# A change to a kernel

A Trainium2 kernel in raw Bass. Each change is traced through the code before it is run; then its result is given, and at the end why.

## The inputs

From the reference program:

~~~python
kernel_name = 'mk_flamingo_gated_d1_seqx_r4_1186a5'
~~~

The reference program's inputs, by name, type and shape:

~~~text
x: float32 [32, 256, 256]
ctx_2048: float32 [32, 77, 512]
g_xattn: float32 [1]
g_ffn: float32 [1]
L0_xattn_Wq: float32 [256, 1024]
L0_xattn_Wkv: float32 [512, 2048]
L0_xattn_null_kv: float32 [2, 64]
L0_xattn_Wout: float32 [1024, 256]
L0_xattn_ln_scale: float32 [256]
L0_xattn_ln_bias: float32 [256]
L0_ffn_Wr: float32 [256, 32]
L0_ffn_br: float32 [32]
L0_ffn_Wg_s: float32 [256, 128]
L0_ffn_bg_s: float32 [128]
L0_ffn_Wu_s: float32 [256, 128]
L0_ffn_bu_s: float32 [128]
L0_ffn_Wd_s: float32 [128, 256]
L0_ffn_bd_s: float32 [256]
L0_ffn_Wg: float32 [32, 256, 128]
L0_ffn_bg: float32 [32, 128]
L0_ffn_Wu: float32 [32, 256, 128]
L0_ffn_bu: float32 [32, 128]
L0_ffn_Wd: float32 [32, 128, 256]
L0_ffn_bd: float32 [32, 256]
~~~

## The kernel

This version passes the check below. Parts that the changes do not touch are left out, as marked.

~~~python
from collections import namedtuple
from contextlib import ExitStack
import concourse.bass as bass
from concourse import mybir
F32 = mybir.dt.float32
F32R = mybir.dt.float32r
I32 = mybir.dt.int32
U32 = mybir.dt.uint32
ACT = mybir.ActivationFunctionType
ALU = mybir.AluOpType
AX = mybir.AxisListType
P = 128
B, N, D = 32, 256, 256
M, CTX = 77, 512
J = M + 1
HEADS, DH = 16, 64
INNER = HEADS * DH
# ... lines 18 to 20 left out
DC, CC = D // P, CTX // P
T = B * N
SCALE = DH ** -0.5
LN_EPS, OUT_EPS = 1e-5, 1e-6
ROUTED, TOPK = 32, 8
I = 128
# ... lines 27 to 29 left out
PAGE = 512
# ... lines 31 to 35 left out
DENSE = T // PAGE
BATCHES = PAGE // N
ROUNDS = DENSE + OPENED
DEPTH = 4
XT = 3
# ... lines 41 to 57 left out
RING = ["X", "N2", "Oa", "T0a", "Ob", "T1a", "L", "Q0", "T1b", "Q1", "PV0a", "PV0b", "R", "T2a", "T3a", "Q2", "T3b", "Q3",
# ... lines 59 to 62 left out
EVICTED = [n for n in RING if n[0] not in "OLR"]
UNITS = 2 * TT
REST = J - DH
BUFFERS = 3
# ... lines 67 to 82 left out
def nth(names, name, b):
    return (b + 1) * len(names) + (names.index(name) + 1)
# ... lines 85 to 101 left out
def context_phase(nc, ctx, dram, ident, wq, wo, x_rows, norm):
    def sb(name, shape, dt=F32):
        return ctx.enter_context(nc.sbuf_tensor(name, shape, dt))
    def sem(name):
        return ctx.enter_context(nc.semaphore(name))
    wkv = [sb(f"wkv_{s}", [P, CC, 2 * INNER], F32R) for s in "hl"]
    stage = [sb(f"stage{i}", [P, PIECE]) for i in range(STAGES)]
    rows = sb("ctx_rows", [P, CTILES, CTX])
    ctxT = [sb(f"ctxT_{s}", [P, CC, CROWS], F32R) for s in "hl"]
    keys = [[sb(f"keys{i}_{s}", [P, CBATCHES, KPART, 2 * J], F32R) for s in "hl"] for i in range(KSLOTS)]
# ... lines 112 to 147 left out
    def at(names, name, g):
# ... lines 149 to 154 left out
    with nc.Block() as block:
        @block.sync
        def _(sp):
# ... lines 158 to 180 left out
            def step(g):
                for name in CRING:
                    if not made_in(name, g):
                        continue
                    if name[0] == "K" and int(name[2]) % KPART == KPART - 1:
                        i, unit = int(name[1]), key_unit(name, g)
                        first = int(name[2]) // KPART * KPART * 2 * J
                        sp.wait_ge(lo, at(CRING, name, g))
# ... lines 189 to 195 left out
                    elif name[0] == "V" and name[2] == "1":
                        unit = value_unit(name, g)
                        sp.wait_ge(lo, at(CRING, name, g))
# ... lines 199 to 202 left out
                    elif name[0] == "C":
                        t = int(name[1])
                        ahead = 1 if name == "C4" else 2
                        if g + ahead < CGROUPS:
                            sp.wait_ge(full, at(CRING, name, g))
# ... lines 208 to 218 left out
        def _(pool):
# ... lines 220 to 237 left out
        def _(act):
            skip, signal = counted(CRING, hi)
            def split_high(i):
                _, dst, factor = pieces[i]
                act.wait_ge(w_loaded[i % STAGES], 16 * (i // STAGES + 1))
                act.activation(dst[0], staged(i), ACT.Copy, scale=factor).then_inc(w_hi, 1)
            def step(g):
                for name in CRING:
# ... lines 246 to 248 left out
                    act.wait_ge(full, at(CRING, name, g))
# ... lines 250 to 286 left out
        def _(dve):
# ... lines 288 to 300 left out
            def split_low(i):
                _, dst, factor = pieces[i]
                dve.wait_ge(w_hi, i + 1)
                dve.scalar_tensor_tensor(out=dst[1], in0=staged(i), scalar=factor, in1=dst[0].bitcast(F32),
                                         op0=ALU.mult, op1=ALU.subtract).then_inc(w_lo, 1)
            def step(g):
                for name in CRING:
# ... lines 308 to 311 left out
                    dve.wait_ge(hi, at(CRING, name, g))
# ... lines 313 to 351 left out
        def _(pe):
            skip, signal = counted(CRING, full)
            def free(name, g):
                i, step = CRING.index(name) - CBANK, g
                while True:
# ... lines 357 to 360 left out
                    if i < len(CRING) and made_in(CRING[i], step):
                        pe.wait_ge(lo, at(CRING, CRING[i], step))
                        return
                    i -= CBANK
            def step(g):
                for name in CRING:
# ... lines 367 to 377 left out
                    elif name[0] == "K":
                        if name[2] == "0":
                            pe.wait_ge(lo, at(CRING, "C4", g) if i else at(CRING, "C3", g - 1))
# ... lines 381 to 386 left out
                    else:
                        if name == "V00" and g == 0:
                            pe.wait_ge(w_lo, 2 * CC)
                        col = INNER + int(name[2]) * 512
# ... lines 391 to 397 left out
def weight_views(w):
    return (w[:, 0:DC * I].rearrange("p (c i) -> p c i", c=DC), w[:, DC * I:2 * DC * I].rearrange("p (c i) -> p c i", c=DC),
            w[:, 2 * DC * I:EW])
def attention_phase(nc, ctx, across, dram, stores, ident, wq, wo, opened_by, rows, kept_index, ahead, norm):
    def sb(name, shape, dt=F32):
        return ctx.enter_context(nc.sbuf_tensor(name, shape, dt))
    def sem(name):
        return across.enter_context(nc.semaphore(name))
# ... lines 406 to 412 left out
    outT = [sb(f"outT_{s}", [P, PAIRS, N], F32R) for s in "hl"]
# ... lines 414 to 422 left out
    rstd = [None, *(sb(f"rstd{i}", [P, TT]) for i in (1, 2))]
    shift = [None, *(sb(f"shift{i}", [P, TT]) for i in (1, 2))]
# ... lines 425 to 430 stand in the diff
    shared = sb("shared", [P, EW])
    bias_rows = sb("bias_rows", [3 * ROUTED, D])
    shared_row = sb("shared_row", [1, D])
    shared_row_split = [sb(f"shared_row_{s}", [1, D], F32R) for s in "hl"]
    before = sb("before", [P, P], F32R)
# ... lines 436 to 467 left out
    xnT = [sb(f"xnT_{s}", [P, DC, N], F32R) for s in "hl"]
    kT = [sb(f"kT_{s}", [P, PAIRS, 2 * J], F32R) for s in "hl"]
    v_main = [sb(f"v_main{i}", [P, 2, PAIRS, P], F32R) for i in range(2)]
    v_rest = [sb(f"v_rest{i}", [P, 2, 2, HP, P], F32R) for i in range(2)]
    qT = [sb(f"qT_{s}", [P, PAIRS, N], F32R) for s in "hl"]
    exps = [sb(f"exps{i}", [P, PAIRS, J]) for i in range(2)]
    probs = [sb(f"probs{i}", [P, PAIRS * J]) for i in range(2)]
    pT = [sb(f"pT_{s}", [P, HP + 1, N], F32R) for s in "hl"]
# ... lines 476 to 483 left out
    x1_stored, weights_stored, scattered, x2_stored = stores.x1, stores.weights, stores.scattered, stores.x2
    x2_ahead, shared_row_ready, stack_placed = stores.x2_ahead, stores.shared_split, stores.stack_placed
# ... lines 486 to 489 left out
    ring_full, ring_hi, ring_lo = sem("ring_full"), sem("ring_hi"), sem("ring_lo")
    sim_full, max_done, exp_done = sem("sim_full"), sem("max_done"), sem("exp_done")
    inv_done, probs_ready = sem("inv_done"), sem("probs_ready")
# ... lines 493 to 502 stand in the diff
    def rest_values(batch, part, half, pair):
        return v_rest[batch % 2][0:PAIRS * REST, part, half, pair, :]
# ... lines 505 to 512 left out
    def destination(name, b):
        ps = bank(name, b)
        by_two = ps[:, :].rearrange("p (c n) -> p c n", c=2)
        if name in ("X", "N2"):
            return by_two, [t[:, :, :] for t in (xnT if name == "X" else x2T)]
        if name in ("T1b", "T3b"):
            return ps[0:PAIRS * REST, 0:N], [t[0:PAIRS * REST, HP, :] for t in pT]
        if name[0] == "T":
            tt = int(name[1]) % 2
            return ps[:, :].rearrange("p (h n) -> p h n", h=4), [t[:, 0:HP, tt * P:(tt + 1) * P] for t in pT]
        if name[0] == "Q":
            q = 2 * int(name[1])
            return by_two, [t[:, q:q + 2, :] for t in qT]
        q = HP * int(name[2]) + 2 * "ab".index(name[3])
        return by_two, [t[:, q:q + 2, :] for t in outT]
    def sync(sp, dense):
        def load_keys(batch):
            for part, name in zip(kT, ("keys_h", "keys_l")):
                sp.dma_start(part[:, :, :].rearrange("p q j -> p (q j)").bitcast(F32), dram[name][batch]).then_inc(keys_loaded, 16)
# ... lines 532 to 544 left out
        def fill_pages(b, i):
# ... lines 546 to 552 left out
            first = (FLIGHT * fills_by(b - 1) + i * pages) * PAGE
            sp.dma_start(dram["pages"][first:first + pages * PAGE, :].rearrange("(a p q) f -> p a q f", p=P, q=PQ),
# ... lines 555 to 563 left out
        def load_ahead():
            for dst, name in zip(weight_views(shared), ("Wg_s", "Wu_s", "Wd_s")):
# ... lines 566 to 570 left out
            with nc.allow_non_contiguous_dma(reason="two columns of 128 elements"):
                for i, name in enumerate(("bg_s", "bu_s")):
                    sp.dma_start(ahead["shared_bias"][:, i:i + 1], dram[name].unsqueeze(1)).then_inc(ahead_loaded, 16)
        def place_shared_row():
            sp.wait_ge(shared_row_ready, 1)
            sp.wait_ge(stack_cleared, 1)
            for i, part in enumerate(shared_row_split):
                sp.dma_start(ahead["bias_stack"][3 * ROUTED + i:3 * ROUTED + i + 1, :].bitcast(F32), part[:, :].bitcast(F32)).then_inc(stack_placed, 16)
        def step(b, par, h):
            if b == B - 2:
# ... lines 581 to 590 stand in the diff
            if 0 <= b <= B - 1:
                if b > 0:
                    sp.wait_ge(biased, b)
                sp.dma_start(x_res[:, :, :], x_tiles[b]).then_inc(res_loaded, 16)
            fill_pages(b, 0)
            if -1 <= b <= B - 2:
                if b == -1:
                    sp.wait_ge(zeroed, 1)
                elif b >= 1:
                    sp.wait_ge(ring_full, nth(RING, "PV1b", b - 1))
# ... lines 601 to 607 left out
                                     null_rows[:, :, :, :].rearrange("p s f d -> p (s f) d").bitcast(F32)).then_inc(null_placed, 16)
            fill_pages(b, 1)
            if 0 <= b <= B - 2:
# ... lines 611 to 619 stand in the diff
                next(dense)
                place_shared_row()
            if 1 <= b <= B:
                sp.wait_ge(summed, b)
                sp.dma_start(x1_tiles[b - 1], x1[1 - par][:, :, :]).then_inc(x1_stored[1 - par], 16)
            fill_pages(b, 3)
            if b == B:
                next(dense)
            if b == B + 1:
                next(dense)
                next(dense)
# ... lines 631 to 633 left out
            if b == B:
                next(dense)
        iterations(step)
        for _ in dense:
            pass
    def gpsimd(pool, dense):
# ... lines 640 to 669 left out
        def scatter(b, picks):
            batch = b - 3
            for k in picks:
                at = batch * TT * TOPK + k
                pool.indirect_dma_start(dram["pages"], bass.IndirectOffsetOnAxis(ap=kept_index[:, at:at + 1].bitcast(U32), axis=0),
                                        buffer(batch)[:, k // TOPK, :], None).then_inc(scattered[batch % BUFFERS], 16)
        def step(b, par, h):
            scatters = 3 <= b < B
            if 1 <= b <= B:
# ... lines 679 to 684 left out
                pool.tensor_tensor(x1[1 - par][:, :, :], x_res[:, :, :], bias_row[:, :].unsqueeze(1).broadcast_to([P, TT, D]),
                                   ALU.add).then_inc(biased, 1)
# ... lines 687 to 697 left out
            if 1 <= b <= B:
                pool.wait_ge(applied[1], b)
                pool.tensor_tensor(z[:, :, :], z[:, :, :], scale_row[:, :].unsqueeze(1).broadcast_to([P, TT, D]),
                                   ALU.mult).then_inc(scaled, 1)
                pool.wait_ge(scaled, b)
                pool.tensor_tensor(x1[1 - par][:, :, :], x1[1 - par][:, :, :], z[:, :, :], ALU.add).then_inc(summed, 1)
# ... lines 704 to 726 left out
        for _ in dense:
            pass
    def scalar(act, dense):
        skip, signal = counted(EVICTED, ring_hi)
        def prepare():
# ... lines 732 to 734 left out
            act.activation(router_w[:, :, 0, :], router[:, :, :], ACT.Copy).then_inc(router_hi, 1)
# ... lines 736 to 744 left out
                last.then_inc(exp_done, 1)
        def high(name, b):
# ... lines 747 to 756 stand in the diff
            act.wait_ge(stack_cleared, 1)
            act.activation(ahead["bias_stack"][0:3 * ROUTED, :], bias_rows[:, :], ACT.Copy).then_inc(shared_hi, 1)
            act.activation(shared_row_split[0][:, :], shared_row[:, :], ACT.Copy).then_inc(shared_hi, 1)
# ... lines 760 to 764 left out
        def apply_x(batch):
# ... lines 766 to 769 left out
            for t in range(TT):
                at = batch * TT + t
                last = act.activation(xn[:, t, :], x_in[:, t, :] if batch else rows[0][:, t, 0:D], ACT.Identity,
                                      bias=norm["shift"][:, at:at + 1], scale=norm["rstd"][:, at:at + 1])
            last.then_inc(applied[0], 1)
        def step(b, par, h):
            here = 0 <= b <= B - 1
            if b == -2:
                act.wait_ge(null_loaded, 16)
                act.activation(null_rows[:, 0, :, :], null_v[:, :].unsqueeze(1).broadcast_to([1, 2, DH]), ACT.Copy).then_inc(null_hi, 1)
            if b == 0:
                prepare()
            if -1 <= b <= B - 2:
                if b >= 0:
                    act.wait_ge(ring_full, nth(RING, "X", b - 1))
                apply_x(b + 1)
            if here:
                exp(0, b)
# ... lines 788 to 793 stand in the diff
                    split_shared()
                if name == "N2" and b == B + 1:
                    next(dense)
                    next(dense)
                if name == "N2" and here:
# ... lines 799 to 804 stand in the diff
                    act.wait_ge(route_made, routed("logits", b))
                    act.activation(exp_logits[:, :, :], logits[:, :, :], ACT.Exp, scale=-1.0).then_inc(exp_logits_done, 1)
                if name == "Q1" and 1 <= b <= B:
                    act.wait_ge(ring_full, nth(RING, "Ob", b))
                    if b >= 2:
                        act.wait_ge(summed, b - 1)
                    apply(1, z, lambda t: bank("Ob", b)[:, t * D:(t + 1) * D], b - 1)
                if name == "Q1" and b == B:
                    next(dense)
                    next(dense)
# ... lines 815 to 818 left out
                if name == "Q3" and b == B:
                    next(dense)
        iterations(step)
        for _ in dense:
            pass
    def vector(dve, dense):
        skip, signal = counted(EVICTED, ring_lo)
        def prepare():
# ... lines 827 to 830 left out
            dve.tensor_tensor(router_w[:, :, 1, :], router[:, :, :], router_w[:, :, 0, :].bitcast(F32), ALU.subtract).then_inc(router_lo, 1)
# ... lines 832 to 835 left out
        def normalise(u, b):
# ... lines 837 to 840 left out
            if n >= 2:
                before_b, before_u = divmod(n - 2, UNITS)
                dve.wait_ge(ring_full, nth(RING, "T1b" if before_u < 2 else "T3b", before_b))
# ... lines 844 to 864 left out
        def route(gap, b, par, h):
            if gap == "logits":
                dve.wait_ge(ring_full, nth(RING, "L", b))
# ... lines 868 to 895 left out
            elif gap == "placed":
                if b == 2:
                    dve.wait_ge(routing_set, 8)
                dve.wait_ge(ring_full, nth(RING, "R", b))
# ... lines 900 to 914 left out
            elif gap == "moved":
                made_by("page", b)
                dve.scalar_tensor_tensor(out=moved[:, :], in0=page[par][:, :], scalar=float(PAGE), in1=page_end[:, :],
                                         op0=ALU.mult, op1=ALU.subtract).then_inc(route_made, 1)
# ... lines 919 to 949 left out
        def low(name, b):
            if not runs(name, b):
                return skip()
            dve.wait_ge(ring_hi, nth(EVICTED, name, b))
            src, dst = destination(name, b)
            signal(dve.tensor_tensor(dst[1], src, dst[0].bitcast(F32), ALU.subtract))
        def split_shared():
            dve.wait_ge(ahead_loaded, 144)
            down = shared[:, 2 * DC * I:EW]
# ... lines 959 to 961 left out
            dve.tensor_tensor(ahead["shared_split"][1][:, :], shared[:, :],
                              ahead["shared_split"][0][:, :].bitcast(F32), ALU.subtract)
            low_rows = slice(2 * ROUTED, 3 * ROUTED)
            dve.tensor_tensor(ahead["bias_stack"][low_rows, :], bias_rows[low_rows, :],
                              ahead["bias_stack"][low_rows, :].bitcast(F32), ALU.subtract)
            dve.tensor_tensor(shared_row_split[1][:, :], shared_row[:, :], shared_row_split[0][:, :].bitcast(F32),
                              ALU.subtract).then_inc(shared_row_ready, 1)
        def step(b, par, h):
            here, routes = 0 <= b <= B - 1, 2 <= b <= B + 1
            if b == -1:
                dve.wait_ge(null_hi, 1)
                dve.tensor_tensor(null_rows[:, 1, :, :], null_v[:, :].unsqueeze(1).broadcast_to([1, 2, DH]),
                                  null_rows[:, 0, :, :].bitcast(F32), ALU.subtract).then_inc(null_lo, 1)
            if b == 0:
                prepare()
            if here:
                maximum(0, b)
                maximum(1, b)
                normalise(0, b)
# ... lines 981 to 986 stand in the diff
                    split_shared()
                    next(dense)
                if name == "N2" and b == B + 1:
                    next(dense)
                if name == "T3b" and 1 <= b <= B:
                    dve.wait_ge(summed, b)
                    statistics(2, lambda t: x1[1 - par][:, t, :], b - 1)
                if name == "T0a" and 1 <= b <= B:
                    dve.wait_ge(ring_full, nth(RING, "Ob", b))
                    statistics(1, lambda t: bank("Ob", b)[:, t * D:(t + 1) * D], b - 1)
                if name in ROUTE_AFTER and routes:
                    for part in ROUTE_AFTER[name]:
                        route(part, b, par, h)
                if (name == "T1a" and b >= B) or (name in ("T3a", "PV1b") and b == B):
                    next(dense)
                if name == "T1b" and here:
                    normalise(2, b)
                if name == "Q1" and here:
                    normalise(3, b)
        iterations(step)
        for _ in dense:
            pass
    def tensor(pe, dense):
        skip, signal = counted(RING, ring_full)
        def similarity(u, b):
            n = UNITS * b + u
            pe.wait_ge(ring_lo, nth(EVICTED, "Q3", b - 1))
# ... lines 1014 to 1022 left out
        def accumulate(out, products):
            for k, (left, right) in enumerate(products):
                last = split_product(pe, out, left, right, start=k == 0, stop=k == len(products) - 1)
            return last
        def free(name, b):
            i, at = RING.index(name) - 1, b
            while at >= -1:
                if i < 0:
                    i, at = i + len(RING), at - 1
                elif bank_of(RING[i], at) == bank_of(name, b) and runs(RING[i], at):
                    held = RING[i]
                    if held[0] == "O":
                        pe.wait_ge(applied[1], at)
                    elif held == "L":
                        pe.wait_ge(route_made, routed("logits", at))
                    elif held == "R":
# ... lines 1039 to 1044 stand in the diff
        def output(name, b, par, h):
            if not runs(name, b):
                return skip()
# ... lines 1048 to 1050 left out
            if name == "X":
                pe.wait_ge(applied[0], b + 2)
                for c in range(DC):
                    for t in range(TT):
                        last = pe.transpose(ps[:, c * N + t * P:c * N + (t + 1) * P], xn[:, t, c * P:(c + 1) * P], ident[:, :])
# ... lines 1056 to 1060 left out
            elif name[0] == "T":
# ... lines 1062 to 1065 left out
            elif name[0] == "Q":
                pe.wait_ge(ring_lo, nth(EVICTED, "X", b))
                for i in range(2):
                    col = (2 * int(name[1]) + i) * P
                    last = accumulate(ps[:, i * N:(i + 1) * N],
                                      [([w[:, c, col:col + P] for w in wq], [t[:, c, :] for t in xnT]) for c in range(DC)])
            elif name[0] == "P":
# ... lines 1073 to 1076 left out
                pe.wait_ge(ring_lo, nth(EVICTED, f"T{2 * half + 1}b", b))
                for i in range(2):
                    pair = 2 * "ab".index(name[3]) + i
                    last = accumulate(ps[:, i * N:(i + 1) * N],
                                      [([main_values(b, part, HP * half + pair) for part in range(2)], [t[:, pair, :] for t in pT]),
                                       ([rest_values(b, part, half, pair) for part in range(2)], [t[0:PAIRS * REST, HP, :] for t in pT])])
            elif name[0] == "O":
                pe.wait_ge(ring_lo, nth(EVICTED, "PV1b", b - 1))
# ... lines 1085 to 1087 left out
            elif name == "L":
                if b == 2:
                    pe.wait_ge(router_lo, 1)
                pe.wait_ge(ring_lo, nth(EVICTED, "N2", b))
                for t in range(TT):
# ... lines 1093 to 1096 left out
                    for c in range(DC):
                        last = pe.matmul(out[:, 0:ROUTED], x2T[1][:, c, t * P:(t + 1) * P], router_w[:, c, 0, :],
                                         start=False, stop=c == DC - 1)
# ... lines 1100 to 1108 left out
            else:
                pe.wait_ge(applied[2], b - 1)
                for c in range(DC):
                    for t in range(TT):
                        last = pe.transpose(ps[:, c * N + t * P:c * N + (t + 1) * P], buffer(b - 2)[:, t, c * P:(c + 1) * P], ident[:, :])
            signal(last)
        def step(b, par, h):
            here = 0 <= b <= B - 1
            if here:
                similarity(0, b)
                similarity(1, b)
            for name in RING if b >= -1 else ():
                output(name, b, par, h)
                if name == "Oa" and here:
                    similarity(2, b)
                    similarity(3, b)
                if name == "L" and b == B:
                    next(dense)
                    pe.wait_ge(route_made, routed("logits", b))
                    next(dense)
                if name == "R" and b == B:
                    next(dense)
                    next(dense)
                if name in ("N2", "L") and b == B + 1:
                    next(dense)
        iterations(step)
# ... lines 1135 to 1142 stand in the diff
    def sem(name):
        return across.enter_context(nc.semaphore(name))
    shared_split, bias_stack, shared_bias = ahead["shared_split"], ahead["bias_stack"], ahead["shared_bias"]
    xin = [sb(f"xin{i}", [P, PQ, ROW]) for i in range(DEPTH)]
    w_raw = [sb(f"w_raw{i}", [P, PACKED]) for i in range(DEPTH)]
    w_split = [[sb(f"w{i}_{s}", [P, EW], F32R) for s in "hl"] for i in range(DEPTH)]
# ... lines 1149 to 1153 left out
    page_no = sb("page_no", [P, 2])
    owner_sum = sb("owner_sum", [P, 2])
    owner_wide = sb("owner_wide", [P, 2, P])
# ... lines 1157 to 1165 stand in the diff
    hid = [[sb(f"hid{i}_{s}", [P, PAGE], F32R) for s in "hl"] for i in range(2)]
    y = [sb(f"y{i}", [P, PQ, D]) for i in range(DEPTH)]
    parts = [sb("parts0", [P, TOPK + 1, D]), sb("parts1", [P, TOPK + 1, D]), late_parts, sb("parts3", [P, TOPK + 1, D])]
    row_weight = [sb(f"row_weight{i}", [P, PQ]) for i in range(DEPTH)]
    gu = [[ctx.enter_context(nc.psum_tensor(f"{n}{i}", [P, PAGE], F32)) for n in ("gate_ps", "up_ps")] for i in range(2)]
    yps = ctx.enter_context(nc.psum_tensor("yps", [P, PQ, D], F32))
    xps = ctx.enter_context(nc.psum_tensor("xps", [P, DC, PAGE], F32))
    table_set, owner_found, owner_spread, owner_full, owner_ready = (
        sem(n) for n in ("table_set", "owner_found", "owner_spread", "owner_full", "owner_ready"))
# ... lines 1175 to 1178 left out
    weights_loaded = [sem(f"weights_loaded{i}") for i in range(DEPTH)]
    w_loaded = [sem(f"w2_loaded{i}") for i in range(DEPTH)]
    xT_loaded = [sem(f"xT_loaded{i}") for i in range(XT)]
# ... lines 1182 to 1193 stand in the diff
    result_rows = dram["results"].rearrange("(n p q) d -> n p q d", q=PQ, p=P)
    dense_tiles = dram["dense"].rearrange("(n q p) d -> n p q d", q=PQ, p=P)
    dense_rows = dram["dense"].rearrange("(b t p) d -> b t p d", t=TT, p=P)
    out_tiles = dram["out"].rearrange("b (t p) d -> b t p d", t=TT, p=P)
    first_turn = DENSE // DEPTH
# ... lines 1199 to 1201 left out
    def opened_pages(batch):
        return ROUTED - 1 + (batch + 1) * N * TOPK // PAGE
# ... lines 1204 to 1217 left out
    def rounds(step, first=0):
        for n in range(first, ROUNDS):
            turn, s = n // DEPTH, n % DEPTH
            step(turn, s, turn - LAG if turn >= LAG else None)
            yield
# ... lines 1223 to 1225 left out
        return TT * (batch % 2) + t
    def x1_rows(s):
        return parts[s // 2][:, PQ * (s % 2):PQ * (s % 2 + 1), :]
# ... lines 1229 to 1238 stand in the diff
            for batch in range(BATCHES * n, BATCHES * (n + 1)):
                sp.wait_ge(stores.weights[batch % BUFFERS], 16 * (batch // BUFFERS + 1))
            sp.dma_start(weights[n % DEPTH][:, :, 0:ROUTED], weight_tiles[n]).then_inc(weights_loaded[n % DEPTH], 16)
        def load(turn, s):
            n = number(turn, s)
            j = page_of(turn, s)
            if not is_first_page(turn):
                sp.wait_ge(row_ready, j - DEPTH + 1)
                sp.wait_ge(x_full, DC * (n - DEPTH + 1))
# ... lines 1248 to 1252 left out
        def load_x1(n):
# ... lines 1254 to 1256 left out
            for batch in range(BATCHES * n, BATCHES * (n + 1)):
                sp.wait_ge(stores.x1[batch % 2], 16 * (batch // 2 + 1))
            sp.dma_start(x1_rows(s), x1_tiles[n]).then_inc(x1_loaded[s], 16)
        def store(turn, s):
# ... lines 1261 to 1264 left out
            else:
                sp.wait_ge(act_out, n - DENSE + 1)
# ... lines 1267 to 1274 left out
        def step(turn, s, batch=None):
# ... lines 1276 to 1280 left out
            if exists(turn, s, 3) and n + 3 >= DENSE:
                if n + 3 == DENSE:
                    sp.wait_ge(owner_ready, 2)
                    for i in range(BUFFERS):
                        sp.wait_ge(stores.scattered[i], 16 * TT * TOPK * len(range(i, B, BUFFERS)))
# ... lines 1286 to 1320 left out
    def gpsimd(pool):
        pool.iota(expert_no[:, :], [[1, ROUTED]], base=0, channel_multiplier=0, allow_small_or_imprecise_dtypes=True).then_inc(table_set, 1)
        pool.iota(page_no[:, :], [[P, 2]], base=1, channel_multiplier=1, allow_small_or_imprecise_dtypes=True).then_inc(table_set, 1)
        yield
        for batch in range(B):
            last_round = DENSE + opened_pages(batch) - 1
            done = dram["results"][0:opened_pages(batch) * PAGE, :]
            for s in range(DEPTH):
                pool.wait_ge(stored[s], 16 * ((last_round - s) // DEPTH + 1))
            for t in range(TT):
                if batch >= 2:
                    pool.wait_ge(combined[t], batch - 1)
                for k in range(TOPK):
                    at = (batch * TT + t) * TOPK + k
                    pool.indirect_dma_start(parts[slot(batch, t)][:, k, :], None, done,
                                            bass.IndirectOffsetOnAxis(ap=kept_index[:, at:at + 1].bitcast(U32), axis=0)
                                            ).then_inc(parts_loaded[slot(batch, t)], 16)
    def scalar(act):
        def x_high(turn, s):
            m = number(turn, s)
            if is_dense(turn):
                act.wait_ge(x_full, DC * (m + 1))
                if m >= DEPTH:
                    act.wait_ge(down_full, 2 * (m - DEPTH + 1))
                act.activation(weightT[s][:, :], xps[:, 0, :], ACT.Copy).then_inc(x_hi, DC)
                return
# ... lines 1347 to 1352 stand in the diff
                act.wait_ge(down_full, 2 * (number(turn, s) - DEPTH + 1))
            act.activation(w_split[s][0][:, :], w_raw[s][:, 0:EW], ACT.Copy).then_inc(w_hi, 1)
        def evict(turn, s):
            m = number(turn, s)
            act.wait_ge(row_ready, m - DENSE + 1)
            act.wait_ge(stored[s], 16 * turn)
            for q in range(PQ):
                if q % 2 == 0:
                    act.wait_ge(down_full, 2 * m + 1 + q // 2)
                last = act.activation(y[s][:, q, :], yps[:, q, :], ACT.Copy, scale=row_weight[s][:, q:q + 1])
            last.then_inc(act_out, 1)
        def step(turn, s, batch=None):
# ... lines 1365 to 1377 left out
                w_high(*moved_by(turn, s, 2))
            act.wait_ge(hidden_ready, n + 1)
# ... lines 1380 to 1385 stand in the diff
            step(n // DEPTH, n % DEPTH)
    def vector(dve):
        def x_low(turn, s):
            m = number(turn, s)
            if is_dense(turn):
                dve.wait_ge(x_hi, DC * (m + 1))
                low_rows = slice(ROUTED, 2 * ROUTED)
                dve.tensor_tensor(weightT[s][low_rows, :], xps[low_rows, 0, :], weightT[s][low_rows, :].bitcast(F32),
                                  ALU.subtract).then_inc(x_lo, DC)
                return
            for c in range(DC):
# ... lines 1397 to 1402 stand in the diff
            dve.tensor_copy(w[:, :, ROUTED:3 * ROUTED].rearrange("p q (a e) -> p q a e", a=2),
                            w[:, :, 0:ROUTED].unsqueeze(2).broadcast_to([P, PQ, 2, ROUTED])).then_inc(weights_spread, 1)
        def w_low(turn, s):
            dve.wait_ge(w_hi, page_of(turn, s) + 1)
            dve.tensor_tensor(w_split[s][1][:, :], w_raw[s][:, 0:EW], w_split[s][0][:, :].bitcast(F32), ALU.subtract).then_inc(w_lo, 1)
# ... lines 1408 to 1424 left out
        def sum_half(batch, t):
            part = parts[slot(batch, t)]
            dve.wait_ge(parts_loaded[slot(batch, t)], 16 * TOPK * (batch // 2 + 1))
            dve.tensor_tensor(part[:, 0:4, :], part[:, 0:4, :], part[:, 4:8, :], ALU.add).then_inc(added, 1)
        def sum_rest(batch, t):
            part, before = parts[slot(batch, t)], 3 * (batch * TT + t)
            dve.wait_ge(added, before + 1)
            dve.tensor_tensor(part[:, 0:2, :], part[:, 0:2, :], part[:, 2:4, :], ALU.add).then_inc(added, 1)
            dve.wait_ge(added, before + 2)
            dve.tensor_tensor(part[:, 0, :], part[:, 0, :], part[:, 1, :], ALU.add).then_inc(added, 1)
# ... lines 1435 to 1438 left out
            dve.tensor_tensor(out_rows[t][:, :], part[:, 0, :], part[:, TOPK, :], ALU.add).then_inc(combined[t], 1)
# ... lines 1440 to 1454 left out
        def step(turn, s, batch=None):
# ... lines 1456 to 1468 left out
            if n + 2 < DENSE:
# ... lines 1470 to 1473 left out
            dve.wait_ge(up_full, n + 1)
            bias = shared_bias[:, 1:2] if is_dense(turn) else w_raw[s][:, EW + 1:EW + 2]
            dve.scalar_tensor_tensor(out=hidden[s % 2][:, :], in0=gu[s % 2][1][:, :], scalar=bias, in1=act_gate[s % 2][:, :],
                                     op0=ALU.add, op1=ALU.mult).then_inc(hidden_ready, 1)
            if exists(turn, s, 2) and not is_dense(moved_by(turn, s, 2)[0]):
# ... lines 1479 to 1489 stand in the diff
        yield
        for n in range(2):
            spread(n)
        x_low(0, 0)
        yield from rounds(step)
# ... lines 1495 to 1501 left out
    def tensor(pe):
        def turn_rows(turn, s):
# ... lines 1504 to 1506 left out
            else:
                if m == DENSE:
                    pe.wait_ge(owner_ready, 2)
                pe.wait_ge(rows_loaded[s], 16 * (turn - first_turn + 1))
            if not (isinstance(m, int) and m == 0):
                pe.wait_ge(x_lo, DC * m)
            if is_dense(turn):
                for q in range(PQ):
                    last = pe.transpose(xps[:, 0, q * P:(q + 1) * P], weights[s][:, q, :], ident[:, :])
                last.then_inc(x_full, DC)
                return
            for c in range(DC):
                for q in range(PQ):
                    last = pe.transpose(xps[:, c, q * P:(q + 1) * P], xin[s][:, q, c * P:(c + 1) * P], ident[:, :])
                last.then_inc(x_full, 1)
        def gate_up(turn, s):
# ... lines 1523 to 1533 stand in the diff
            if not (isinstance(n, int) and n < 2):
                pe.wait_ge(hidden_ready, n - 1)
            w = shared_split if is_dense(turn) else w_split[s]
            for part, done in ((0, gate_full), (1, up_full)):
                for c in range(DC):
                    col = (part * DC + c) * I
                    last = split_product(pe, gu[s % 2][part][:, :], [t[:, col:col + I] for t in w],
                                         [t[:, c, :] for t in xT[n % XT]], start=c == 0, stop=c == DC - 1)
                last.then_inc(done, 1)
        def down(turn, s):
            m = number(turn, s)
            if m == 0:
                pe.wait_ge(stores.stack_placed, 32)
            pe.wait_ge(hid_lo, m + 1)
            if not (isinstance(m, int) and m == 0):
                if is_dense(moved_by(turn, s, -1)[0]):
                    pe.wait_ge(dve_out, m)
                else:
                    pe.wait_ge(act_out, m - DENSE)
            if is_dense(turn):
                pe.wait_ge(x_lo, DC * (m + 1))
            w = shared_split if is_dense(turn) else w_split[s]
            for q in range(PQ):
                cols = slice(q * P, (q + 1) * P)
                last = split_product(pe, yps[:, q, :], [h[:, cols] for h in hid[s % 2]], [t[:, 2 * DC * I:EW] for t in w],
                                     start=True, stop=not is_dense(turn))
                if is_dense(turn):
                    last = pe.matmul(yps[:, q, :], weightT[s][:, cols], bias_stack[:, :], start=False, stop=True)
# ... lines 1562 to 1583 left out
def layer(nc, dram):
    with ExitStack() as across:
        def sb(name, shape, dt=F32):
            return across.enter_context(nc.sbuf_tensor(name, shape, dt))
# ... lines 1588 to 1598 left out
        stores = Stores(sems("x1_stored", 2), sems("weights_stored", BUFFERS), sems("scattered", BUFFERS), *sems("x2_stored", 1),
                        *sems("x2_ahead", 1), *sems("shared_split", 1), *sems("stack_placed", 1))
        wq = [sb(f"wq_{s}", [P, DC, INNER], F32R) for s in "hl"]
        with ExitStack() as weights:
            wo = [weights.enter_context(nc.sbuf_tensor(f"wo_{s}", [P, PAIRS, D], F32R)) for s in "hl"]
            with ExitStack() as ctx:
                context_phase(nc, ctx, dram, ident, wq, wo, rows, norm)
            with ExitStack() as ctx:
                attend = attention_phase(nc, ctx, across, dram, stores, ident, wq, wo, opened_by, rows, kept_index, ahead, norm)
        with ExitStack() as ctx:
            experts = expert_phase(nc, ctx, across, dram, stores, ident, opened_by, kept_index, ahead, wq)
            with nc.Block() as block:
                @block.sync
                def _(sp):
                    attend.sync(sp, experts.sync(sp))
                @block.gpsimd
                def _(pool):
                    attend.gpsimd(pool, experts.gpsimd(pool))
                @block.scalar
                def _(act):
                    attend.scalar(act, experts.scalar(act))
                @block.vector
                def _(dve):
                    attend.vector(dve, experts.vector(dve))
                @block.tensor
                def _(pe):
# ... lines 1625 to 1628 left out
def kernel(**inputs):
# ... lines 1630 to 1633 left out
    arrays, dram = {}, {}
    for given, name in INPUTS.items():
        arrays[f"in_{name}"] = np.ascontiguousarray(inputs[given])
    by_row = [np.asarray(inputs[f"L0_ffn_{n}"]).reshape(ROUTED, DC, P, I).transpose(0, 2, 1, 3).reshape(ROUTED, P, DC * I) for n in ("Wg", "Wu")]
    columns = [np.asarray(inputs[f"L0_ffn_{n}"])[:, :, None] for n in ("bg", "bu")]
    arrays["in_experts"] = np.ascontiguousarray(np.concatenate(by_row + [np.asarray(inputs["L0_ffn_Wd"])] + columns, axis=2))
    for name, array in arrays.items():
        dram[name[3:]] = nc.dram_tensor(name, array.shape, F32, kind="ExternalInput").ap()
    dram["out"] = nc.dram_tensor("out_dram", (B, N, D), F32, kind="ExternalOutput").ap()
# ... lines 1643 to 1649 stand in the diff
    dram["dense"] = nc.dram_tensor("dense_dram", (T, D), F32, kind="Internal").ap()
    dram["results"] = nc.dram_tensor("results_dram", (PAGES * PAGE, D), F32, kind="Internal").ap()
    layer(nc, dram)
    return run_bass_kernel_spmd(nc, [arrays], core_ids=[0]).results[0]["out_dram"]
~~~

## The check

Each version is built for the chip and then run in the instruction-level simulator with its race detector on. The run must end, and the outputs must be finite and agree with the reference within bounds. A version can fail by a data race, a semaphore race, a deadlock, NaN or inf, wrong values, a read of memory that it has not written, or a refusal by the build. The simulator fills memory that was never written with NaN and refuses most reads of bytes that still belong to an earlier tile.

## Change 1, to the kernel above

~~~diff
--- before.py
+++ after.py
@@ -425,6 +425,7 @@
     z = sb("z", [P, TT, D])
     x1 = [sb(f"x1_{i}", [P, TT, D]) for i in range(2)]
     x2T = [sb(f"x2T_{s}", [P, DC, N], F32R) for s in "hl"]
+    x2T_whole = sb("x2T_whole", [P, DC, N])
     router = sb("router_raw", [P, DC, ROUTED])
     router_w = sb("router_split", [P, DC, 2, ROUTED], F32R)
     router_bias = sb("router_bias", [P, ROUTED])
@@ -493,10 +494,10 @@
     stats_done, aggregated, var_done, eps_done, rstd_done, shift_done = (
         [None, *(sem(f"{n}{i}") for i in (1, 2))] for n in ("stats_done", "aggregated", "var_done", "eps_done", "rstd_done", "shift_done"))
     applied = [sem(f"applied{i}") for i in range(3)]
-    biased, scaled, summed = sem("biased"), sem("scaled"), sem("summed")
+    biased, whole_copied, scaled, summed = sem("biased"), sem("whole_copied"), sem("scaled"), sem("summed")
     x_tiles = dram["x"].rearrange("b (t p) d -> b p t d", p=P)
     x1_tiles = dram["x1"].rearrange("(b t p) d -> b p t d", t=TT, p=P)
-    x2_cols = [dram[f"x2T_{s}"].rearrange("c p n -> p c n") for s in "hl"]
+    x2_cols = dram["x2T"].rearrange("c p n -> p c n")
     weight_tiles = dram["weights"].rearrange("(b t p) e -> b p t e", t=TT, p=P)
     def main_values(batch, part, pair):
         return v_main[batch % 2][:, part, pair, :]
@@ -581,10 +582,9 @@
                 load_ahead()
             if b == B - 1:
                 sp.wait_ge(ring_full, nth(RING, "Q3", B - 2))
-                sp.wait_ge(x2_stored, 32 * (B - 3))
-                for i, tile in enumerate(xT_ahead(wq)):
-                    for cols, part in zip(x2_cols, tile):
-                        sp.dma_start(part[:, :, :].bitcast(F32), cols[:, :, i * PAGE:(i + 1) * PAGE]).then_inc(x2_ahead, 16)
+                sp.wait_ge(x2_stored, 16 * (B - 3))
+                for i, tile in enumerate(whole_ahead(wq)):
+                    sp.dma_start(tile.bitcast(F32), x2_cols[:, :, i * PAGE:(i + 1) * PAGE]).then_inc(x2_ahead, 16)
             if -1 <= b <= B - 3:
                 sp.wait_ge(applied[0], b + 2)
                 sp.dma_start(x_in[:, :, :], x_tiles[b + 2]).then_inc(x_loaded, 16)
@@ -611,9 +611,8 @@
                 sp.wait_ge(sim_full, UNITS * (b + 1))
                 load_keys(b + 1)
             if 2 <= b <= B + 1:
-                sp.wait_ge(ring_lo, nth(EVICTED, "N2", b))
-                for cols, part in zip(x2_cols, x2T):
-                    sp.dma_start(cols[:, :, (b - 2) * N:(b - 1) * N], part[:, :, :].bitcast(F32)).then_inc(x2_stored, 16)
+                sp.wait_ge(whole_copied, b - 1)
+                sp.dma_start(x2_cols[:, :, (b - 2) * N:(b - 1) * N], x2T_whole[:, :, :]).then_inc(x2_stored, 16)
             fill_pages(b, 2)
             if b == B:
                 sp.wait_ge(ring_lo, nth(EVICTED, "PV1b", B - 1))
@@ -747,10 +746,12 @@
             if not runs(name, b):
                 return skip()
             act.wait_ge(ring_full, nth(RING, name, b))
-            if name == "N2" and b >= 3:
-                act.wait_ge(x2_stored, 32 * (b - 2))
             src, dst = destination(name, b)
             signal(act.activation(dst[0], src, ACT.Copy))
+        def whole(b):
+            if b >= 3:
+                act.wait_ge(x2_stored, 16 * (b - 2))
+            act.activation(x2T_whole[:, :, :], destination("N2", b)[0], ACT.Copy).then_inc(whole_copied, 1)
         def split_shared():
             act.wait_ge(shared_gated, 1)
             act.activation(ahead["shared_split"][0][:, :], shared[:, :], ACT.Copy).then_inc(shared_hi, 1)
@@ -788,6 +789,8 @@
                 exp(1, b)
             if b < -1:
                 return
+            if b == B:
+                next(dense)
             for name in EVICTED:
                 high(name, b)
                 if name == "N2" and b == B:
@@ -799,6 +802,8 @@
                     exp(2, b)
                 if name == "T0a" and here:
                     exp(3, b, 0, PAIRS // 2)
+                if name == ("T0a" if here else "N2") and 2 <= b <= B + 1:
+                    whole(b)
                 if name == "T1a" and here:
                     exp(3, b, PAIRS // 2, PAIRS)
                 if name == "Q1" and 2 <= b <= B + 1:
@@ -981,6 +986,8 @@
                 maximum(2, b)
                 normalise(1, b)
                 maximum(3, b)
+            if b == B:
+                next(dense)
             for name in EVICTED if b >= -1 else ():
                 low(name, b)
                 if name == "N2" and b == B:
@@ -1039,6 +1046,8 @@
                         pe.wait_ge(route_made, routed("next_end", at))
                     else:
                         pe.wait_ge(ring_lo, nth(EVICTED, held, at))
+                        if held == "N2":
+                            pe.wait_ge(whole_copied, at - 1)
                     return
                 else:
                     i -= 1
@@ -1135,8 +1144,10 @@
         for _ in dense:
             pass
     return Programs(sync, gpsimd, scalar, vector, tensor)
-def xT_ahead(wq):
-    return [[w[:, :, i * PAGE:(i + 1) * PAGE] for w in wq] for i in range(INNER // PAGE)]
+def whole_ahead(wq):
+    return [wq[0][:, :, i * PAGE:(i + 1) * PAGE] for i in range(INNER // PAGE)]
+def first_xT(wq):
+    return [wq[1][:, :, i * PAGE:(i + 1) * PAGE] for i in range(2)]
 def expert_phase(nc, ctx, across, dram, stores, ident, opened_by, kept_index, ahead, wq):
     def sb(name, shape, dt=F32):
         return ctx.enter_context(nc.sbuf_tensor(name, shape, dt))
@@ -1157,9 +1168,11 @@
     owner_row = sb("owner_row", [1, PAGES], I32)
     owner = sb("owner", [P, PAGES])
     weights = [sb(f"weights{i}", [P, PQ, P]) for i in range(DEPTH)]
-    xT = xT_ahead(wq)
-    early = len(xT)
-    xT += [[sb(f"xT{i}_{s}", [P, DC, PAGE], F32R) for s in "hl"] for i in range(early, XT)]
+    whole = [tile.bitcast(F32) for tile in whole_ahead(wq)]
+    early = len(whole)
+    xT = [first_xT(wq)]
+    xT += [[sb(f"xT{i}_{s}", [P, DC, PAGE], F32R) for s in "hl"] for i in range(1, XT)]
+    whole += [sb(f"whole{i}", [P, DC, PAGE]) for i in range(early, XT)]
     weightT = [sb(f"weightT{i}", [P, PAGE], F32R) for i in range(DEPTH)]
     act_gate = [sb(f"act_gate{i}", [P, PAGE]) for i in range(2)]
     hidden = [sb(f"hidden{i}", [P, PAGE]) for i in range(2)]
@@ -1182,12 +1195,13 @@
     x_full, x_hi, x_lo, w_hi, w_lo = (sem(n) for n in ("x_full", "x_hi", "x_lo", "w2_hi", "w2_lo"))
     gate_full, up_full, silu_done, hidden_ready, hid_hi, hid_lo, down_full = (
         sem(n) for n in ("gate_full", "up_full", "silu_done", "hidden_ready", "hid_hi", "hid_lo", "down_full"))
+    whole_hi, whole_lo = sem("whole_hi"), sem("whole_lo")
     act_out, dve_out, picked, row_ready = sem("act_out"), sem("dve_out"), sem("picked"), sem("row_ready")
     stored = [sem(f"stored{i}") for i in range(DEPTH)]
     parts_loaded = [sem(f"parts_loaded{i}") for i in range(2 * TT)]
     dense_loaded = [sem(f"dense_loaded{i}") for i in range(TT)]
     added, combined = sem("added"), [sem(f"combined{i}") for i in range(TT)]
-    x2_cols = [dram[f"x2T_{s}"].rearrange("c p n -> p c n") for s in "hl"]
+    x2_cols = dram["x2T"].rearrange("c p n -> p c n")
     x1_tiles = dram["x1"].rearrange("(n q p) d -> n p q d", q=PQ, p=P)
     weight_tiles = dram["weights"].rearrange("(n q p) e -> n p q e", q=PQ, p=P)
     page_rows = dram["pages"].rearrange("(n p q) f -> n p q f", q=PQ, p=P)
@@ -1229,10 +1243,9 @@
     def sync(sp):
         def load_x2(n):
             if n >= XT:
-                sp.wait_ge(up_full, n - XT + 1)
-            sp.wait_ge(stores.x2, 32 * (BATCHES * (n + 1)))
-            for cols, part in zip(x2_cols, xT[n % XT]):
-                sp.dma_start(part[:, :, :].bitcast(F32), cols[:, :, n * PAGE:(n + 1) * PAGE]).then_inc(xT_loaded[n % XT], 16)
+                sp.wait_ge(whole_lo, n - XT + 1)
+            sp.wait_ge(stores.x2, 16 * (BATCHES * (n + 1)))
+            sp.dma_start(whole[n % XT][:, :, :], x2_cols[:, :, n * PAGE:(n + 1) * PAGE]).then_inc(xT_loaded[n % XT], 16)
         def load_weights(n):
             if n >= DEPTH:
                 sp.wait_ge(x_full, DC * (n - DEPTH + 1))
@@ -1347,6 +1360,14 @@
             for c in range(DC):
                 act.wait_ge(x_full, DC * m + c + 1)
                 act.activation(xT[m % XT][0][:, c, :], xps[:, c, :], ACT.Copy).then_inc(x_hi, 1)
+        def whole_high(n):
+            if n < early:
+                act.wait_ge(stores.x2_ahead, 16 * early)
+            else:
+                act.wait_ge(xT_loaded[n % XT], 16 * (n // XT + (n % XT >= early)))
+            if n >= XT:
+                act.wait_ge(up_full, n - XT + 1)
+            act.activation(xT[n % XT][0][:, :, :], whole[n % XT][:, :, :], ACT.Copy).then_inc(whole_hi, 1)
         def w_high(turn, s):
             act.wait_ge(w_loaded[s], 16 * (turn - first_turn + 1))
             if not is_first_page(turn):
@@ -1380,6 +1401,11 @@
             if not (isinstance(n, int) and n < 2):
                 act.wait_ge(down_full, 2 * (n - 1))
             act.activation(hid[s % 2][0][:, :], hidden[s % 2][:, :], ACT.Copy).then_inc(hid_hi, 1)
+            if n + 2 < DENSE:
+                whole_high(n + 2)
+        for n in range(2):
+            whole_high(n)
+        yield
         x_high(0, 0)
         yield from rounds(step)
         for n in range(ROUNDS, ROUNDS + 2):
@@ -1397,6 +1423,9 @@
                 dve.wait_ge(x_hi, DC * m + c + 1)
                 dve.tensor_tensor(xT[m % XT][1][:, c, :], xps[:, c, :], xT[m % XT][0][:, c, :].bitcast(F32),
                                   ALU.subtract).then_inc(x_lo, 1)
+        def whole_low(n):
+            dve.wait_ge(whole_hi, n + 1)
+            dve.tensor_tensor(xT[n % XT][1][:, :, :], whole[n % XT][:, :, :], xT[n % XT][0][:, :, :].bitcast(F32), ALU.subtract).then_inc(whole_lo, 1)
         def spread(n):
             dve.wait_ge(weights_loaded[n % DEPTH], 16 * (n // DEPTH + 1))
             w = weights[n % DEPTH]
@@ -1479,11 +1508,16 @@
                 w_low(*moved_by(turn, s, 2))
             dve.wait_ge(hid_hi, n + 1)
             dve.tensor_tensor(hid[s % 2][1][:, :], hidden[s % 2][:, :], hid[s % 2][0][:, :].bitcast(F32), ALU.subtract).then_inc(hid_lo, 1)
+            if n + 2 < DENSE:
+                whole_low(n + 2)
             if n in OWNERS:
                 find_owners(n - OWNERS[0])
             if n == OWNERS[1]:
                 dve.wait_ge(owner_found, 2)
                 dve.tensor_copy(owner_wide[:, :, :], owner_sum[:, :].unsqueeze(2).broadcast_to([P, 2, P])).then_inc(owner_spread, 1)
+        for n in range(2):
+            whole_low(n)
+        yield
         for w in weights:
             dve.memset(w[:, :, ONES.stop:], 0.0)
             dve.memset(w[:, :, ONES], 1.0)
@@ -1523,11 +1557,8 @@
             n = number(turn, s)
             if n == 0:
                 pe.wait_ge(stores.shared_split, 1)
-                pe.wait_ge(stores.x2_ahead, 32 * early)
             if is_dense(turn):
-                loads = n // XT + (n % XT >= early)
-                if loads:
-                    pe.wait_ge(xT_loaded[n % XT], 32 * loads)
+                pe.wait_ge(whole_lo, n + 1)
             else:
                 pe.wait_ge(x_lo, DC * (n + 1))
                 pe.wait_ge(w_lo, page_of(turn, s) + 1)
@@ -1643,7 +1674,7 @@
     dram["x1"] = nc.dram_tensor("x1_dram", (T, D), F32, kind="Internal").ap()
     for part in "hl":
         dram[f"keys_{part}"] = nc.dram_tensor(f"keys_{part}_dram", (B, P, PAIRS * 2 * J), F32, kind="Internal").ap()
-        dram[f"x2T_{part}"] = nc.dram_tensor(f"x2T_{part}_dram", (DC, P, T), F32, kind="Internal").ap()
+    dram["x2T"] = nc.dram_tensor("x2T_dram", (DC, P, T), F32, kind="Internal").ap()
     dram["values"] = nc.dram_tensor("values_dram", (B * M, 2 * INNER), F32, kind="Internal").ap()
     dram["weights"] = nc.dram_tensor("weights_dram", (T, ROUTED), F32, kind="Internal").ap()
     dram["pages"] = nc.dram_tensor("pages_dram", (PAGES * PAGE, ROW), F32, kind="Internal").ap()
~~~

### Trace

1. The hunks, in order.
- Attention buffers: `x2T_whole` [128, 2, 256] F32 is added.
- Semaphores: `whole_copied` is added, and `x2_cols` becomes one DRAM tensor.
- sync, `b == B - 1`: two ahead loads go into `wq[0]`, and `x2_stored` counts by 16.
- sync, x2 store: it waits on `whole_copied` and stores `x2T_whole`.
- scalar `high`/`whole`: the copy from the N2 bank is new, and the `x2_stored` wait moves into it.
- scalar `step`: one extra `next(dense)` at B, and `whole(b)` after T0a, or after N2 once `here` is false.
- vector `step`: one extra `next(dense)` at B.
- tensor `free`: it also waits on `whole_copied` for a held N2.
- Expert buffers: `xT[0]` lies in `wq[1]`, `xT1`, `xT2` and `whole2` are allocated, and `whole[0..1]` lie in `wq[0]`.
- Expert programs: `load_x2`, `whole_high`, `whole_low` and `gate_up` use `whole_hi`, `whole_lo` and new counts.
- kernel: one DRAM tensor `x2T`.

2. Attention counts. `whole(b)` runs for b = 2..33 (B = 32) and raises `whole_copied` to b-1, which is what the store waits for. `whole(3)` waits `x2_stored` 16, meaning the store of step 2; `whole(33)` waits 496 = 16*31. Only one store is in flight, so no partial count of a later DMA can meet a wait. The ahead load waits 16*29; steps 2..30 give 29 stores. It reads columns 0..1023, batches 0..3. Closed.

3. Is `wq` dead when overwritten? sync waits `ring_full` for Q3 of step B-2, the last Q before `similarity` of batch B-1. `whole_high(0)` writes `wq[1]` after `x2_ahead` 32, which follows that wait. Closed.

4. Expert counts and reuse. `whole_high(2)` waits `xT_loaded[2]` 16; n = 3 waits slot 0 at 16; n = 4 slot 1 at 16; n = 5 slot 2 at 32; n = 15 slot 0 at 80, its fifth load. `load_x2(3)` waits `whole_lo` 1, so both readers of `whole[0]` are finished. `whole_high(3)` waits `up_full` 1 before overwriting `xT[0][0]`; the low write follows through `whole_hi`. `gate_up(n)` waits `whole_lo` n+1. No data race on these tiles.

5. Operands. `whole` copies PSUM to SBUF on ScalarE, which is legal; `whole_low` subtracts SBUF from SBUF on VectorE. The N2 bank has readers on ScalarE and VectorE. The Trainium skill's PSUM page says two engines in one bank and quadrant collide, reads included. VectorE `low("N2", b)` waits only for ScalarE's `high`. Is `whole(b)` ordered after `low`? For b < B, it follows `high("T0a")`, which proves only that PE filled T0a. Nothing printed makes ScalarE wait for `ring_lo` of N2. For b >= B, `whole(b)` follows `high` with no wait on `ring_lo`. Two overlapping reads of one bank may thus meet. Whether the detector counts read against read is not shown by any printed line; the diff is not decided on that alone.

6. New tiles in freed attention memory. `xT1` is written by `whole_high(1)` at the start of step B, when ScalarE has passed `ring_full` of PV1b, B-1, so Q, similarity, T and PV are complete. The offsets depend on left-out allocations (406-422, 436-467, 1149-1153), so the overlap with live routing tiles cannot be formed. The growth is 2 KiB in attention and 12 KiB in the expert part; the total cannot be formed either.

7. Generator ticks. Scalar's extra `yield` matches the extra `next(dense)` at B; vector's likewise. Scalar then runs dense step 0 and 1 at Q1, step 2 at Q3 of step B, and steps 3 and 4 at N2 of step B+1 (lines 815-818 could only add to these).

8. What does scalar wait for in those ticks? Each step n now ends with `whole_high(n + 2)`. Step 3 needs `load_x2(5)`, step 4 needs `load_x2(6)`: `xT_loaded[0]` at 16*(6//3+0) = 32. Before the change no ScalarE dense step waited for a later x2 load; only PE's `gate_up(n)` did.

9. Where is `load_x2(6)` issued? sync's printed ticks in step B are three: after the PV1b wait, after `fill_pages(b, 3)`, and at the end. In step B+1 the x2 store comes first: `sp.wait_ge(whole_copied, b - 1)`, value 32. Only afterwards come its two `next(dense)`. At best those three ticks are sync steps 0, 1, 2. The body's loading lines 1268-1280 are left out, but the printed page branch uses a distance of three (`n + 3 >= DENSE`), and XT = 3 gives the same for x2: loads through 5. `load_x2(6)` would be in step 3, after the store's wait.

10. Who raises `whole_copied` to 32? `whole(33)`, on ScalarE, at N2 of step B+1. In the loop body its `if name == ("T0a" if here else "N2")` stands after `if name == "N2" and b == B + 1:` with its two `next(dense)`. So ScalarE must end step 4 first, and step 4 ends on `whole_high(6)`. The circle: ScalarE waits `xT_loaded[0]` for `load_x2(6)`; sync, in order, waits `whole_copied` 32; `whole(33)` stands behind ScalarE's wait.

11. Did the old code have that circle? Its store waited `ring_lo` of N2, B+1. That comes from `low("N2")`, which precedes VectorE's tick at N2, and needs ScalarE's `high("N2")`, which precedes its two ticks. So sync was independent of steps 3 and 4, and the move of the wait creates the edge.

12. Could the load be earlier? With a distance of four, sync step 2 would issue it: its wait `whole_lo` 4 is met by VectorE step 1, and the circle opens. The printed lines suggest three but do not fix it. A second danger is similar: in B+1, VectorE reaches step 4 at T1a; if L's bank is the one N2 held, PE's new `whole_copied` wait before L would hold up routing and then that step. `bank_of` is left out.

13. Step B itself. At Q1, ScalarE step 0 needs `load_x2(2)` and step 1 `load_x2(3)`. sync's first two ticks depend on `whole(B)`, made at N2, and on `summed` B, fed by `apply(1, ...)`, which precedes the ticks at Q1. No circle there.

14. Weighing. The counts, the reuse of `wq` and the slot rotation hold. The read overlap of step 5 and the placement of step 6 are only possible faults. The circle of step 10 would be met on every schedule if x2 loads run three steps ahead, as the printed distance suggests. The forecast is a hang in step B+1, with the hidden load distance as the main uncertainty.

Verdict before the run: it deadlocks (chance of passing: 35 in 100).

### Result

The version failed with a data race.

~~~text
PsumBankConflict: PSUM bank conflict (core 0): Activation READ(ring2) and the earlier DVE READ(ring2) both use PSUM bank 6, partitions 0-31, and nothing orders them: the earlier instruction is DVE instruction #427 and engine Activation is only synchronized with DVE instructions through #425.
Prior Instruction I-18098 : DVE TensorTensor wait:S[ring_hi]>=50 out=[dt.float32r@x2T_l_set:[[512, 128], [1, 512]]] in=[dt.float32@ring2_set:[[512, 128], [1, 512]], dt.float32@x2T_h_set:[[512, 128], [1, 512]]] op=AluOpType.subtract  update:S[ring_lo]++1
Current Instruction I-11769 : ACT Activation out=[dt.float32@x2T_whole_set:[[512, 128], [1, 512]]] in=[dt.float32@ring2_set:[[512, 128], [1, 512]], 0, 1, 0] func=ActivationFunctionType.Copy  update:S[whole_copied]++1
~~~

## Trying a fix

Step 5 found it: `whole(b)` (I-11769) and `low("N2", b)` (I-18098, DVE #427) both read `ring2`, bank 6. Activation is synchronized only through #425. A `ring_lo` wait in `whole` supplies the order. Step 10's likely circle needs `whole(33)` ahead of the ticks.

~~~diff
--- before.py
+++ after.py
@@ -752,4 +752,5 @@
             if b >= 3:
                 act.wait_ge(x2_stored, 16 * (b - 2))
+            act.wait_ge(ring_lo, nth(EVICTED, "N2", b))
             act.activation(x2T_whole[:, :, :], destination("N2", b)[0], ACT.Copy).then_inc(whole_copied, 1)
         def split_shared():
@@ -794,4 +795,6 @@
             for name in EVICTED:
                 high(name, b)
+                if name == "N2" and B <= b <= B + 1:
+                    whole(b)
                 if name == "N2" and b == B:
                     split_shared()
@@ -803,5 +806,5 @@
                 if name == "T0a" and here:
                     exp(3, b, 0, PAIRS // 2)
-                if name == ("T0a" if here else "N2") and 2 <= b <= B + 1:
+                if name == "T0a" and here and b >= 2:
                     whole(b)
                 if name == "T1a" and here:
~~~

The wait orders the second read after the VectorE read of the same bank, and `low("N2", b)` needs only `high`, so no circle arises there. With `whole(33)` before the two ticks, the store no longer depends on `whole_high(6)`. The main risk is a fault that the race hid: `xT1` and `whole2` lie in freed attention memory at offsets that cannot be formed, and `xT1` is written at the start of step B. Chance of passing: 66 in 100.

The patched version passed the check.

The pass confirms that the `ring_lo` wait orders the two reads, though the patched version was not run on a chip. The patch cures the fault. ScalarE runs in order, so its work after `whole(b)` now also waits for `low`; in steps B and B+1 that includes `split_shared` and the two ticks. That `low("N2", b)` "needs only `high`" names its semaphore wait alone: it also stands behind VectorE's earlier work. The earlier place for `whole` in steps B and B+1 rests on left-out load lines. No run tested it alone, so neither the circle nor its need is proven. Step 10's circle concerns `whole(33)`, not `whole(32)`.

## Why change 1 failed

The rule is in the message and in the Trainium skill's PSUM page: two engines on one bank and quadrant collide, read against read included. Before the change, the N2 bank's one ScalarE read was `high`, and `ring_hi` put `low` after it. On trn2 that page measured wrong data and error 1004 when such streams overlap, so on a chip the data may be wrong whenever these two reads overlap.

The trace in hindsight. Step 5 found the pair, then dropped it: "Whether the detector counts read against read is not shown by any printed line". The page it cited includes ScalarE-read with VectorE-read, and the check runs with its race detector on. With "Nothing printed makes ScalarE wait for `ring_lo` of N2", that was enough to forecast a data race. The step's sentence on b >= B leaves out waits that do order the pair: in step B `split_shared` stands before `whole(32)`, and VectorE raises the `shared_gated` that it waits for only after `low`; in step B+1 ScalarE's dense steps before `whole(33)` wait for `hidden_ready` counts that VectorE raises only at its ticks from N2 on, after `low`.

Step 14 put a conditional hang in step B+1 above an unordered pair that is met batches earlier. Steps 9 and 10 built that hang on an assumed load distance of three, taken from the page branch and `XT`. The runs leave it open: the failing version stopped earlier, and the patched version does not have this circle. There `if name == "N2" and B <= b <= B + 1:` runs `whole(b)` before ScalarE's two `next(dense)` in step B+1. The added `ring_lo` wait is met by `low`, which precedes VectorE's own tick at N2.

The counts in steps 2 to 4 recount correctly.

To carry over. When a change adds a read of a PSUM bank, find what orders it against every access by another engine to the same bank and quadrant, reads as well as writes, because two reads collide too.
